# Two attention blocks and two mixture-of-experts blocks over 1024 tokens

A Trainium2 kernel in Tile, and a series of changes to it. Each change is traced through the code, then its result is given.

`Net` keeps the residual `x`, the accumulator `acc` and the transposed activations `hT` in SBUF while `attention0`, `experts0`, `attention1` and `experts1` run in turn. TensorE transposes and multiplies into PSUM tiles, most of them of tag `b1`, ScalarE and VectorE evacuate and normalise, and weights stream in through rotating pools. `experts1` serves 13 sparse experts through rows of a DRAM tile `self.slots`, with CAP = 336 rows read per expert, and the remaining experts densely. A `tc.If(full == 0)` chooses between `to_slots`, which scatter-adds results into the DRAM tile `self.sums` and reads them back, and `to_all`, which runs every sparse expert on all tokens. Traced tile dependencies order the engines, with pinned instructions and the manual edges of `behind` added in places.

## The inputs

The reference program's inputs, by name, type and shape:

~~~text
L0_attn_X: float32 [1, 1024, 256]
L0_attn_ln_w: float32 [256]
L0_attn_ln_b: float32 [256]
L0_attn_W_in: float32 [256, 768]
L0_attn_W_out: float32 [256, 256]
L0_ffn_Wg: float32 [8, 256, 256]
L0_ffn_Wu: float32 [8, 256, 256]
L0_ffn_Wd: float32 [8, 256, 256]
L0_ffn_Ga: float32 [2, 256, 64]
L0_ffn_Gb: float32 [2, 64, 256]
L0_ffn_Ua: float32 [2, 256, 64]
L0_ffn_Ub: float32 [2, 64, 256]
L0_ffn_Da: float32 [2, 256, 64]
L0_ffn_Db: float32 [2, 64, 256]
L0_ffn_Wr: float32 [256, 8]
L0_ffn_temperature: float32 [1]
L1_attn_Wq: float32 [256, 2048]
L1_attn_Wk: float32 [256, 2048]
L1_attn_Wv: float32 [256, 2048]
L1_attn_Wb: float32 [256, 16]
L1_attn_bb: float32 [16]
L1_attn_Wg: float32 [256, 2048]
L1_attn_Wo: float32 [2048, 256]
L1_attn_qconv_w: float32 [2048, 4]
L1_attn_qconv_b: float32 [2048]
L1_attn_kconv_w: float32 [2048, 4]
L1_attn_kconv_b: float32 [2048]
L1_attn_qn_w: float32 [128]
L1_attn_qn_b: float32 [128]
L1_attn_kn_w: float32 [128]
L1_attn_kn_b: float32 [128]
L1_ffn_gate_weight: float32 [16, 256]
L1_ffn_gate_up_weights: float32 [16, 352, 256]
L1_ffn_down_weights: float32 [16, 256, 176]
L1_ffn_shared_gate_up: float32 [704, 256]
L1_ffn_shared_down: float32 [256, 352]
~~~

## The kernel

This version passes the check below. Parts that the changes do not touch are left out, as marked.

~~~python
import math
from contextlib import ExitStack
import concourse.bass as bass
import concourse.tile as tile
from concourse import mybir
from concourse.masks import make_identity
from concourse._compat import with_exitstack
F32, I32, U32 = mybir.dt.float32, mybir.dt.int32, mybir.dt.uint32
AF = mybir.ActivationFunctionType
ALU = mybir.AluOpType
AX = mybir.AxisListType
PSUM = bass.MemoryType.PSUM
P = 128
T = 1024
TT = T // P
HALF = 512
D = 256
KC = D // P
EPS = 1e-5
H = 16
DH = 16
SLOT = 32
ROT = DH // 2
DK = 128
HG = 2
E0, F0, R0, NL = 8, 256, 64, 2
E1, F1, TOP1 = 16, 176, 4
FS = 2 * F1
SP1 = 13
CP, CT = 112, 3
CAP = CP * CT
SLOTS = SP1 * T
SPARE = 16 * T
FD = FS + (E1 - SP1) * F1
FG1 = 4
L1F = [(lo, min(FG1 * P, FD - lo)) for lo in range(0, FD, FG1 * P)]
FT = F1 - P
UP = 64
GW = 2 * P + UP + FT
SW = KC * GW + 2 * D
S3 = 3
XW, XID, XR = D, D + SP1, D + 16
TRASH = T + 3 * P
G_CENTER = 1.0 / math.e
G_LOWER = 0.5 - math.log(4.0 / 3.0)
G_UPPER = 0.5
C_LNW, C_LNB, C_QCW, C_KCW, C_QCB, C_KCB, C_QNW, C_QNB, C_KNW, C_KNB, C_ALL = (
    0, 2, 4, 68, 132, 148, 164, 165, 166, 167, 168,
)
class Net:
    def __init__(self, ctx, tc, a, out):
        self.tc, self.nc, self.a, self.out = tc, tc.nc, a, out
        nc = self.nc
        self.const = ctx.enter_context(tc.tile_pool(name="const", bufs=1))
        self.keep = ctx.enter_context(tc.tile_pool(name="keep", bufs=1))
        self.wpool = ctx.enter_context(tc.tile_pool(name="wts", bufs=2))
        self.small = ctx.enter_context(tc.tile_pool(name="small", bufs=4))
        self.row = ctx.enter_context(tc.tile_pool(name="row", bufs=3))
        self.dram = ctx.enter_context(tc.tile_pool(name="dram", bufs=1, space=bass.MemoryType.DRAM))
        self.x = self.keep.tile([P, TT, D], F32, name="x")
        self.acc = self.keep.tile([P, TT, D], F32, name="acc")
        self.hT = self.keep.tile([P, KC, T], F32, name="hT")
        xin = a["x"].rearrange("(t p) d -> p t d", p=P)
        def load_x(i):
            nc.sync.dma_start(out=self.x[:, 2 * i : 2 * i + 2, :], in_=xin[:, 2 * i : 2 * i + 2, :])
        self.load_x = load_x
        self.cp = self.const.tile([P, C_ALL], F32, name="cp")
# ... lines 68 to 70 left out
        self.ident = self.const.tile([P, P], F32, name="ident")
        make_identity(nc, self.ident)
        self.nhalf = self.const.tile([P, TT], F32, name="nhalf")
        nc.gpsimd.memset(self.nhalf, -0.5)
        self.mv0 = self.const.tile([P, TT, 2], F32, name="mv0")
        self.mvs = self.const.tile([P, 3, TT, 2], F32, name="mvs")
        self.rss = self.const.tile([P, 3, TT], F32, name="rss")
        self.norms = [0] * (TT // 2)
        self.rs0 = self.const.tile([P, TT], F32, name="rs0")
# ... lines 80 to 84 left out
        with tc.tile_pool(name="late", reuse_waits="tile", bufs=1) as late:
            self.w_out = late.tile([P, KC, D], F32, name="w_out")
            self.oT = late.tile([P, H * SLOT // P, T], F32, name="oT")
            with tc.tile_pool(name="awts", reuse_waits="tile", bufs=1) as aw:
                self.w_in = aw.tile([P, KC, 3 * D], F32, name="w_in")
                self.rope = aw.tile([P, TT, 3, ROT], F32, name="rope")
                nc.sync.dma_start(out=self.w_in, in_=a["w_in"].rearrange("(k p) f -> p k f", p=P))
                nc.sync.dma_start(out=self.rope, in_=a["rope"].rearrange("(t p) j c -> p t j c", p=P))
                self.low = aw.tile([NL * R0, 6, D], F32, name="low")
                self.attention0()
            self.experts0()
        with tc.tile_pool(name="route", reuse_waits="tile", bufs=1) as self.route:
# ... lines 97 to 112 left out
    def load_next(self, after=None):
# ... lines 114 to 117 left out
        w = self.wpool.tile([P, 3 * FG1 * D], F32, tag="w", name=f"w_{kind}_{g}")
        def put(at, n, *shape):
            v = w[:, at : at + n]
            if len(shape) == 2:
                return v.rearrange("p (a b) -> p a b", a=shape[0])
            return v.rearrange("p (a b c) -> p a b c", a=shape[0], b=shape[1])
# ... lines 124 to 162 left out
    def scales(self, srcs):
        nc = self.nc
        n = len(srcs)
        mv = self.small.tile([P, n, 2], F32, tag="mv", name="mv")
        for i, src in enumerate(srcs):
            st = self.small.tile([P, 6], F32, tag="st", name="st")
            nc.vector.bn_stats(st, src)
            nc.vector.bn_aggr(mv[:, i, :], st)
        ve, rs, nb = (self.small.tile([P, n], F32, tag=t, name=t) for t in ("ve", "rs", "nb"))
# ... lines 172 to 175 left out
    def pair(self, v, tp):
        return [v[:, 2 * tp + i, :] for i in range(2)]
    def pinned(self, ins):
        return self.tc.keep_in_program_order(ins)
    def turning(self, ps, tp, acc=None):
        nc, pinned = self.nc, self.pinned
        xs, accs = self.pair(self.x, tp), self.pair(self.acc, tp)
        def small(tag, *shape):
            return self.small.tile([P, 2, *shape], F32, tag=tag, name=tag)
        def stats(mv, i, src):
            st = self.small.tile([P, 6], F32, tag="st", name="st")
            pinned(nc.vector.bn_stats(st, src))
            pinned(nc.vector.bn_aggr(mv[:, i, :], st))
        def scale(mv, rs):
            ve = small("ve")
            pinned(nc.vector.tensor_scalar(ve, mv[:, :, 1], EPS, None, ALU.add))
            nc.gpsimd.tensor_tensor(rs, ve, self.nhalf[:, 0:2], ALU.pow)
# ... lines 193 to 216 left out
        else:
            h = self.row.tile([P, 2, D], F32, tag="h2", name="h")
# ... lines 219 to 225 left out
    SCALED, NORMED, PIECES = 5, 10, 12
    def turn(self, ps, h, tp):
        nc = self.nc
        pt = ps.tile([P, KC, 2, P], F32, tag="b1", name="pt")
        for i in range(2):
            for k in range(KC):
                nc.tensor.transpose(pt[:, k, i, :], h[:, i, k * P : (k + 1) * P], self.ident)
        nc.scalar.copy(
            self.hT[:, :, 2 * tp * P : (2 * tp + 2) * P], pt.rearrange("p k i t -> p k (i t)")
        )
    def turn_over(self, ps, tts):
        def take(t, n):
            for _ in range(n):
                next(t)
        t = self.turning(ps, tts[0] // 2)
        if tts[0] // 2 % 2 == 0:
            take(t, self.SCALED)
            self.first_pair = t
            return
        first = self.first_pair
        take(first, self.NORMED - self.SCALED)
        take(t, self.SCALED)
        take(first, self.PIECES - self.NORMED)
        take(t, self.PIECES - self.SCALED)
        for t in (first, t):
            self.todo.extend([None, None, lambda ps, t=t: t.send(ps)])
    def shifted(self):
        nc = self.nc
        lost = self.small.tile([P, 3, TT], F32, tag="lost", bufs=1, name="lost")
        shift = self.small.tile([P, TT], F32, tag="shift", bufs=1, name="shift")
        nc.gpsimd.tensor_tensor(lost, self.mvs[:, :, :, 0], self.rss, ALU.mult)
        nc.gpsimd.tensor_tensor(shift, lost[:, 0, :], lost[:, 1, :], ALU.add)
        nc.gpsimd.tensor_tensor(shift, shift, lost[:, 2, :], ALU.add)
        nc.gpsimd.tensor_scalar(shift, shift, -1.0, None, ALU.mult)
        for tt in range(TT):
            x = self.x[:, tt, :]
            self.pinned(nc.scalar.activation(x, x, AF.Identity, bias=shift[:, tt : tt + 1]))
    def catch_up(self, ps, n):
        while self.todo and n > 0:
            step = self.todo.pop(0)
            if step is not None:
                step(ps)
            n -= 1
    def turn_out(self, ps, tts):
        nc = self.nc
        rs, nb = self.scales([self.acc[:, tt, :] for tt in tts])
        outv = self.out.rearrange("(t p) d -> p t d", p=P)
        for i, tt in enumerate(tts):
            x, acc = self.x[:, tt, :], self.acc[:, tt, :]
            nc.scalar.activation(
                acc, acc, AF.Identity, scale=rs[:, i : i + 1], bias=nb[:, i : i + 1]
            )
            nc.vector.tensor_tensor(x, x, acc, ALU.add)
            nc.sync.dma_start(out=outv[:, tt, :], in_=x)
    def merged(self, ps):
        nc = self.nc
        views = self.loaded[0]
        for e in range(NL):
            r = slice(e * R0, (e + 1) * R0)
            for i in range(3):
                pl = ps.tile([P, KC, D], F32, tag="b1", name="pl")
# ... lines 287 to 294 left out
    def normed0(self, tts):
# ... lines 296 to 298 left out
        for i, tt in enumerate(tts):
            st = self.small.tile([P, 6], F32, tag="st", name="st")
            nc.vector.bn_stats(st, self.x[:, tt, :])
            nc.vector.bn_aggr(mv[:, i, :], st)
        ve, rsx = (self.small.tile([P, n], F32, tag=t, name=t) for t in ("ve0", "rsx0"))
# ... lines 304 to 306 left out
        for i, tt in enumerate(tts):
            xn = self.row0.tile([P, D], F32, tag="h", bufs=6, name="xn")
# ... lines 309 to 313 left out
    def normed_by_channel(self, tt, xn, ps):
        nc = self.nc
        pt = ps.tile([P, KC, P], F32, tag="b1", name="pt")
# ... lines 317 to 324 left out
    def project0(self, tt, ps, qk, va, rotate):
        nc = self.nc
        pq = ps.tile([P, 2 * D], F32, tag="b1", name="pq")
        pv = ps.tile([P, D], F32, tag="b1", name="pv")
# ... lines 329 to 336 left out
        ra = self.row0.tile([P, 2 * H, ROT], F32, tag="ra", bufs=2, name="ra")
        rb = self.row0.tile([P, 2 * H, ROT], F32, tag="rb", bufs=2, name="rb")
# ... lines 339 to 343 left out
        if rotate is not nc.vector:
            turn = self.row0.tile([P, 2 * H, ROT], F32, tag="rc", bufs=2, name="rc")
# ... lines 346 to 352 left out
    def attention0(self):
        nc, tc = self.nc, self.tc
        G = P // SLOT
        NG = H // G
        QT = TT // 2
        with ExitStack() as ctx:
            self.row0 = ctx.enter_context(tc.tile_pool(name="a_row", reuse_waits="tile", bufs=2))
            big = ctx.enter_context(tc.tile_pool(name="a_big", reuse_waits="tile", bufs=1))
            qkp = ctx.enter_context(tc.tile_pool(name="a_qk", reuse_waits="tile", bufs=2))
            pp = ctx.enter_context(tc.tile_pool(name="a_p", reuse_waits="tile", bufs=6))
            ps = ctx.enter_context(tc.tile_pool(name="a_ps", reuse_waits="tile", bufs=7, space=PSUM))
            pso = ctx.enter_context(tc.tile_pool(name="a_pso", reuse_waits="tile", bufs=1, space=PSUM))
            qk = big.tile([P, TT, 2, H, SLOT], F32, name="qk")
            va = big.tile([P, TT, H, SLOT], F32, name="va")
            oT = self.oT
            kT = big.tile([P, NG, T], F32, name="kT")
# ... lines 369 to 373 left out
            def turned(dst, g, j, hf):
                pt = ps.tile([P, QT, P], F32, tag="b1", name="pt")
                for i in range(QT):
                    s = qk[:, hf * QT + i, j, g * G : (g + 1) * G, :].rearrange("p h c -> p (h c)")
                    nc.tensor.transpose(pt[:, i, :], s, self.ident)
                nc.scalar.copy(dst, pt.rearrange("p a b -> p (a b)"))
            def rows(j):
                return slice(j * SLOT, (j + 1) * SLOT)
            def half(hf):
                return slice(hf * HALF, (hf + 1) * HALF)
# ... lines 384 to 386 left out
            def unsigned(n):
                qh, g = steps[n]
                raws[n] = qkp.tile([P, HALF], F32, tag="qT", bufs=2, name=f"qT_{qh}_{g}")
                turned(raws[n], g, 0, qh)
            def signed(n):
                qh, g = steps[n]
                ready[qh, g] = qkp.tile([P, HALF], F32, tag="qTm", name=f"qTm_{qh}_{g}")
                turned(ready[qh, g], g, 0, qh)
            def largest(first):
# ... lines 396 to 398 left out
                for n, (qh, g) in enumerate(steps):
                    raw = raws.pop(n)
                    pm = self.small.tile([P, QT, G, 2], F32, tag="pm", bufs=2, name="pm")
                    for s, (kh, tt, pair) in enumerate(order):
                        if n == 0 and s == len(order) // 2:
                            turned(kT[:, 0, half(1)], 0, 1, 1)
                        scs = [ps.tile([P, HALF], F32, tag="b1", name="sc") for _ in range(2)]
# ... lines 406 to 446 left out
            def attend(qh, g, alone):
                qm = ready.pop((qh, g))
                po = []
                def summed(st, pe):
                    def do(c):
                        if st == 0:
                            po.append(pso.tile([P, HALF], F32, tag="po", name="po"))
# ... lines 454 to 464 left out
                def score(sc, st, j):
                    nc.tensor.matmul(
                        sc, kT[rows(j), g, st * P : (st + 1) * P], qm[rows(j), :],
                        start=True, stop=True,
                    )
                scale = 1.0 / math.sqrt(DH)
                for st in range(TT):
                    pe = {}
                    pairs = list(reversed(range(G // 2)))
                    if alone():
                        scs = []
                        for pair in pairs:
                            pe[pair] = pp.tile([P, 2, HALF], F32, tag="pe", name="pe")
                            for i in range(2):
                                scs.append((pair, i, ps.tile([P, HALF], F32, tag="b1", name="sc")))
# ... lines 480 to 487 left out
                    for pair in pairs:
                        pe[pair] = pp.tile([P, 2, HALF], F32, tag="pe", name="pe")
                        for i in range(2):
                            sc = ps.tile([P, HALF], F32, tag="b1", name="sc")
# ... lines 492 to 500 left out
            def finished_slowly():
                for _ in range(6):
                    yield
                for tp in range(QT // 2):
                    cx = self.row.tile([P, 2, H, DH], F32, tag="h2", name="cx")
# ... lines 506 to 513 left out
                    def acc(i):
                        po = ps.tile([P, D], F32, tag="b1", name="po")
                        projected(2 * tp + i, cT[:, :, i, :], po)
# ... lines 517 to 519 left out
            def by_token(tt, dst, ps):
                pt = ps.tile([P, H, SLOT], F32, tag="b1", name="pt")
# ... lines 522 to 526 left out
                rec = self.small.tile([P, H, 1], F32, tag="rec", name="rec")
# ... lines 528 to 531 left out
            def by_channel(cx, ps):
                cx = cx.rearrange("p i h c -> p i (h c)")
                pc = ps.tile([P, KC, 2, P], F32, tag="b1", name="pc")
                for i in range(2):
                    for k in range(KC):
                        nc.tensor.transpose(pc[:, k, i, :], cx[:, i, k * P : (k + 1) * P], self.ident)
                cT = self.row.tile([P, KC, 2, P], F32, tag="cT", bufs=2, name="cT")
                nc.scalar.copy(cT, pc)
                return cT
# ... lines 541 to 551 left out
            def finished(qh):
                tps = range(qh * QT // 2, (qh + 1) * QT // 2)
                cxs = {}
                def one(tp, i, ps):
                    if i == 0:
                        cxs[tp] = self.row.tile([P, 2, H, DH], F32, tag="h2", name="cx")
                    by_token(2 * tp + i, cxs[tp][:, i, :, :], ps)
                def two(tp, ps):
                    cxs[tp] = by_channel(cxs[tp], ps)
                def three(tp, ps):
                    cT = cxs.pop(tp)
                    po = ps.tile([P, 2, D], F32, tag="b1", name="po")
                    for i in range(2):
                        projected(2 * tp + i, cT[:, :, i, :], po[:, i, :])
                    self.turn_over(ps, [2 * tp, 2 * tp + 1])
# ... lines 567 to 579 left out
            def project(tt):
                if tt + 1 < TT:
                    self.normed_by_channel(*xns[tt + 1], ps)
                self.project0(tt, ps, qk, va, nc.vector if tt < 6 else nc.gpsimd)
# ... lines 584 to 586 left out
            def beside():
# ... lines 588 to 596 left out
                ve = self.small.tile([P, TT], F32, tag="ve1", bufs=1, name="ve1")
# ... lines 598 to 602 left out
            def pull():
                nonlocal pulled
                pulled += 1
                return next(ahead)
# ... lines 607 to 630 left out
    def first_k(self, pool, sc, n, k):
        nc = self.nc
        sh = [P, TT, n]
        top = pool.tile([P, TT, 8], F32, name="top8")
# ... lines 635 to 637 left out
        within = pool.tile(sh, F32, name="within")
        nc.gpsimd.memset(within, 1.0)
        nc.gpsimd.memset(within[:, :, 0:1], 0.0)
        gt, eq, nth = (pool.tile(sh, F32, name=s) for s in ("gt", "eq", "nth"))
        more = pool.tile([P, TT, 1], F32, name="more")
# ... lines 643 to 653 left out
    def by_token(self, pool, ps, w, n):
        nc = self.nc
        wT = pool.tile([n, T], F32, name="wT")
        for hf in range(2):
            pt = ps.tile([n, 4, P], F32, tag="b1", name="pt")
            for i in range(4):
                nc.tensor.transpose(pt[:, i, :], w[:, hf * 4 + i, :], self.ident)
            nc.scalar.copy(wT[:, hf * HALF : (hf + 1) * HALF], pt.rearrange("n a b -> n (a b)"))
        return wT
    def logits(self, ps, wr, n):
        nc = self.nc
        pl = ps.tile([P, TT, n], F32, tag="b1", name="pl")
        for tt in range(TT):
            for k in range(KC):
                nc.tensor.matmul(
                    pl[:, tt, :], self.hT[:, k, tt * P : (tt + 1) * P], wr[:, k, :],
                    start=(k == 0), stop=(k == KC - 1),
                )
        return pl
    def in_dram(self, name, w, n):
        d = self.dram.tile([n, T], F32, name=name)
        self.nc.sync.dma_start(out=d, in_=w)
        return d
    def gated(self, ps, tmp, wg, wu, mid, m, hf, part=None):
# ... lines 678 to 682 left out
        pg = ps.tile([m, n], F32, tag="b1", name="pg")
        pu = ps.tile([m, n], F32, tag="b1", name="pu")
# ... lines 685 to 687 left out
        sg = tmp.tile([m, n], F32, tag="sg", name="sg")
        nc.scalar.activation(sg, pg, AF.Silu)
        nc.vector.tensor_tensor(mid, sg, pu, ALU.mult)
    def down(self, ps, pieces, first, hf=None, then=None):
        nc = self.nc
        begin, end = (0, TT) if hf is None else (hf * TT // 2, (hf + 1) * TT // 2)
        units = [list(range(tt, tt + 2)) for tt in range(begin, end, 2)]
        for tts in units:
            po = ps.tile([P, len(tts), D], F32, tag="b1", name="po")
            for i, tt in enumerate(tts):
                at = tt - begin
                for n, (left, right) in enumerate(pieces):
                    nc.tensor.matmul(
                        po[:, i, :], left[:, at * P : (at + 1) * P], right,
                        start=(n == 0), stop=(n == len(pieces) - 1),
                    )
            dst = self.acc[:, tts[0] : tts[-1] + 1, :]
            if first:
                nc.scalar.copy(dst, po)
            else:
                nc.vector.tensor_tensor(dst, dst, po, ALU.add)
            if then is not None:
                then(ps, tts)
    def experts(self, ps, tmp, midp, groups, route, weigh, then):
        nc = self.nc
        def start(g, tiles, hf):
            mid = midp.tile([P, len(tiles), HALF], F32, tag="mid", name=f"mid_{g}_{hf}")
            return g, tiles, hf, mid
        def gates(half, some=slice(None)):
            g, tiles, hf, mid = half
            for i, (wg, wu, right, m, row) in list(enumerate(tiles))[some]:
                self.gated(ps, tmp, wg, wu, mid[0:m, i, :], m, hf)
                self.catch_up(ps, 2)
                if g > 1:
                    weight(half, i)
        def weight(half, i):
            g, tiles, hf, mid = half
            m, row = tiles[i][3:]
            w = weigh(row, m)
            if w is not None:
                v = mid[0:m, i, :]
                nc.vector.tensor_tensor(v, v, w[0:m, hf * HALF : (hf + 1) * HALF], ALU.mult)
        def down(*parts):
            pieces = [
                (mid[0:m, i, :], right)
                for _, tiles, _, mid in parts
                for i, (wg, wu, right, m, row) in enumerate(tiles)
            ]
            g, _, hf, _ = parts[-1]
            last = g == len(groups) - 1
            self.down(ps, pieces, g == 0, hf, then if last else None)
            if hf == 1:
                self.load_next()
# ... lines 741 to 777 left out
    def experts0(self):
        nc, tc, a = self.nc, self.tc, self.a
        with ExitStack() as ctx:
            one = ctx.enter_context(tc.tile_pool(name="b_one", reuse_waits="tile", bufs=1))
            midp = ctx.enter_context(tc.tile_pool(name="b_mid", reuse_waits="tile", bufs=4))
            tmp = ctx.enter_context(tc.tile_pool(name="b_tmp", reuse_waits="tile", bufs=3))
            wp = ctx.enter_context(tc.tile_pool(name="b_w", reuse_waits="tile", bufs=4))
            ps = ctx.enter_context(tc.tile_pool(name="b_ps", reuse_waits="tile", bufs=8, space=PSUM))
            wr = one.tile([P, KC, E0], F32, name="wr")
            nc.sync.dma_start(out=wr, in_=a["e0_wr"].rearrange("(k p) e -> p k e", p=P))
            temp = one.tile([P, 1], F32, name="temp")
            nc.sync.dma_start(out=temp, in_=a["e0_t"].partition_broadcast(P))
            spreads = {}
            def route():
                w = self.router0(one, ps, wr, temp)
                yield
                spreads["all"] = self.in_dram("w0", self.by_token(one, ps, w, E0), E0)
                yield
            def weigh(row, m):
                if row not in spreads:
                    t = wp.tile([P, T], F32, tag="w", name="w")
                    nc.sync.dma_start(out=t, in_=spreads["all"][row, :].partition_broadcast(P))
                    spreads[row] = t
                return spreads[row]
            def group(g):
                wg, wu, wd = self.loaded.pop(0)
                return [
                    (
                        lambda k, e=e, f=f: wg[:, e * KC + k, f * P : (f + 1) * P],
                        lambda k, e=e, f=f: wu[:, e * KC + k, f * P : (f + 1) * P],
                        wd[:, e * KC + f, :], P, 2 * g + e,
                    )
                    for e in range(2) for f in range(F0 // P)
                ]
            groups = [lambda g=g: group(g) for g in range(E0 // 2)]
            self.experts(ps, tmp, midp, groups, route(), weigh, self.turn_over)
    def router0(self, one, ps, wr, temp):
        nc = self.nc
        sh = [P, TT, E0]
        def new(name, shape=sh):
            return one.tile(shape, F32, name=name)
# ... lines 819 to 833 left out
        def normed(v, s):
            nc.vector.tensor_scalar(s, s, 1e-8, None, ALU.max)
            nc.vector.reciprocal(s, s)
            nc.vector.tensor_tensor(v, v, s.to_broadcast(sh), ALU.mult)
        def total(v, name):
            s = new(name, [P, TT, 1])
            nc.vector.tensor_reduce(s, v, AX.X, ALU.add)
            return s
# ... lines 842 to 853 left out
    def attention1(self):
        nc, tc, a = self.nc, self.tc, self.a
        C = P
        NC = T // C
        with ExitStack() as ctx:
            one = ctx.enter_context(tc.tile_pool(name="c_one", reuse_waits="tile", bufs=1))
            sp = ctx.enter_context(tc.tile_pool(name="c_st", reuse_waits="tile", bufs=9))
            ps = ctx.enter_context(tc.tile_pool(name="c_ps", reuse_waits="tile", bufs=4, space=PSUM))
            ps2 = ctx.enter_context(tc.tile_pool(name="c_ps2", reuse_waits="tile", bufs=2, space=PSUM))
            idr = one.tile([P, NC, C], F32, name="idr")
            nc.vector.tensor_copy(idr, self.ident.unsqueeze(1).to_broadcast([P, NC, C]))
            wb = one.tile([P, KC, H], F32, name="wb")
            nc.sync.dma_start(out=wb, in_=a["wb"].rearrange("(k p) h -> p k h", p=P))
            bb = one.tile([H, 1], F32, name="bb")
            nc.sync.dma_start(out=bb, in_=a["bb"].unsqueeze(1))
            btok = one.tile([P, NC, H], F32, name="btok")
            rows = self.dram.tile([2, H, T], F32, name="rows")
            two = ctx.enter_context(tc.tile_pool(name="c_two", reuse_waits="tile", bufs=2))
            beta, decay, begin, prod = (
                two.tile([H, NC, C], F32, tag=t, name=s)
                for t, s in (("y", "beta"), ("qg", "decay"), ("sn", "begin"), ("gate", "prod"))
            )
            def flat(v):
                return v.rearrange("h c t -> h (c t)")
            def shares(hf):
                c = slice(hf * HALF, (hf + 1) * HALF)
                pb = ps.tile([H, HALF], F32, tag="b1", name="pb")
                for k in range(KC):
                    nc.tensor.matmul(
                        pb, wb[:, k, :], self.hT[:, k, c], start=(k == 0), stop=(k == KC - 1)
                    )
                nc.scalar.activation(flat(beta)[:, c], pb, AF.Sigmoid, bias=bb)
            nc.gpsimd.memset(begin, 0.0)
            def decays(hf):
                n = slice(hf * NC // 2, (hf + 1) * NC // 2)
                pt = ps.tile([P, NC // 2, H], F32, tag="b1", name="pt")
# ... lines 890 to 902 left out
            def column(at):
                return self.cp[:, at : at + 1]
            def convolved(h, hh, w, cw, cb, nw, nb, z):
                px = ps2.tile([P, T], F32, tag="x2", name="px")
                y = two.tile([P, T], F32, tag="y", name="y")
# ... lines 908 to 934 left out
                st = self.small.tile([P, NC, 6], F32, tag="st8", name="st8")
                for hf in range(2):
                    pt = ps.tile([P, 4, P], F32, tag="b1", name="pt")
# ... lines 938 to 943 left out
                def new(name):
                    return self.small.tile([P, NC], F32, tag=name, name=name)
# ... lines 946 to 956 left out
                sn = two.tile([P, NC, P], F32, tag="sn", name="sn")
# ... lines 958 to 963 left out
                for hf in range(2):
                    pt = ps.tile([P, 4, P], F32, tag="b1", name="pt")
# ... lines 966 to 973 left out
            def begin_group(g):
                wq, wk, wv, wg, wo = self.loaded.pop(0)
                og = two.tile([P, HG, T], F32, tag="og", name="og")
                vb = two.tile([P, NC, HG, DK], F32, tag="vb", name="vb")
                groups[g] = (wq, wk, wv, wg, wo, og, vb)
            def values(g):
                wv, vb = groups[g][2], groups[g][6]
                for n in range(0, NC, 2):
                    pv = ps.tile([P, 2, HG, DK], F32, tag="b1", name="pv")
# ... lines 983 to 996 left out
            def enter(h):
# ... lines 998 to 1001 left out
                kn = two.tile([P, T], F32, tag="kn", name="kn")
                qn = two.tile([P, T], F32, tag="qn", name="qn")
                dec = two.tile([P, NC, C], F32, tag="dec", name="dec")
                spread = two.tile([P, 2, T], F32, tag="spread", name="spread")
                gate = two.tile([P, T], F32, tag="gate", name="gate")
# ... lines 1007 to 1010 left out
                def gated(hf):
                    c = slice(hf * HALF, (hf + 1) * HALF)
                    pg = ps.tile([P, HALF], F32, tag="b1", name="pg")
                    for k in range(KC):
                        nc.tensor.matmul(
                            pg, wg[:, k, hh * DK : (hh + 1) * DK], self.hT[:, k, c],
                            start=(k == 0), stop=(k == KC - 1),
                        )
                    nc.scalar.activation(gate[:, c], pg, AF.Silu)
# ... lines 1020 to 1062 left out
            def tok(n):
                return slice(n * C, (n + 1) * C)
            def attend(h):
# ... lines 1066 to 1068 left out
                qg = two.tile([P, T], F32, tag="qg", name="qg")
# ... lines 1070 to 1072 left out
                def chunks(hf):
                    return enumerate(range(hf * 4, hf * 4 + 4))
                def by_token(hf):
                    pk = ps.tile([P, 4, DK], F32, tag="b1", name="pk")
                    for i, n in chunks(hf):
                        nc.tensor.transpose(pk[:, i, :], kn[:, tok(n)], self.ident)
                    ke = kes[hf] = two.tile([P, 4, DK], F32, tag="ke", name="ke")
                    nc.vector.tensor_tensor(
                        ke, pk, dec[:, hf * 4 : hf * 4 + 4, C - 1 : C].to_broadcast([P, 4, DK]), ALU.mult
                    )
                def within(hf):
                    nonlocal state
                    psc = ps.tile([P, 4, C], F32, tag="b1", name="psc")
                    for i, n in chunks(hf):
                        nc.tensor.matmul(psc[:, i, :], kn[:, tok(n)], qn[:, tok(n)], start=True, stop=True)
                    pr = prs[hf] = two.tile([P, 4, C], F32, tag="pr", name="pr")
                    nc.vector.tensor_tensor(pr, psc, dec[:, hf * 4 : hf * 4 + 4, :], ALU.mult)
                    pkv = ps.tile([P, 4, DK], F32, tag="b1", name="pkv")
# ... lines 1091 to 1096 left out
                    for i, n in chunks(hf):
                        if n == NC - 1:
                            continue
                        new = sp.tile([P, DK], F32, tag="state", name="state")
# ... lines 1101 to 1108 left out
                def gathered(hf):
                    po = ps.tile([P, 4, C], F32, tag="b1", name="po")
# ... lines 1111 to 1123 left out
                if h == H - 1:
# ... lines 1125 to 1134 left out
                    sums = [ps2.tile([P, 2, HALF], F32, tag="x2", name="sums") for _ in range(2)]
# ... lines 1136 to 1157 left out
                if hh == HG - 1:
                    groups.pop(g)
                    self.down(ps, [(og[:, i, :], wo[:, i, :]) for i in range(HG)], g == 0)
                    self.load_next()
                yield
# ... lines 1163 to 1172 left out
    def ways(self):
        nc = self.nc
        def new(name, *shape, dtype=F32):
            return self.route.tile([P, *shape], dtype, name=name)
        self.hrow = new("hrow", TT, XR)
        self.earlier, self.ones = new("earlier", P), new("ones", P)
        self.base = new("base", E1)
        self.blank = new("blank", CT, XR)
        self.slots = self.dram.tile([SLOTS, XR], F32, name="slots")
        self.sums = self.dram.tile([TRASH, D], F32, name="sums")
        nc.gpsimd.memset(self.ones, 1.0)
        nc.gpsimd.affine_select(
            out=self.earlier, in_=self.ones, compare_op=ALU.is_ge, fill=0.0, base=-1,
            pattern=[[1, P]], channel_multiplier=-1,
        )
        nc.gpsimd.iota(
            self.base, [[-T, E1]], base=SPARE, channel_multiplier=0,
            allow_small_or_imprecise_dtypes=True,
        )
        nc.gpsimd.memset(self.blank, 0.0)
        for i in range(CT):
            nc.gpsimd.iota(
                self.blank[:, i, XID : XID + 1].bitcast(I32), [[0, 1]], base=T + i * P,
                channel_multiplier=1,
            )
        nc.gpsimd.memset(self.hrow[:, :, XW:XR], 0.0)
        for tt in range(TT):
            nc.gpsimd.iota(
                self.hrow[:, tt, XID : XID + 1].bitcast(I32), [[0, 1]], base=tt * P,
                channel_multiplier=1,
            )
    def slot_rows(self, e):
        return self.slots[e * T : e * T + CAP, :].rearrange("(i p) c -> p i c", p=CP)
    def empty(self, n):
        nc = self.nc
        if n < SP1:
            self.pinned(nc.sync.dma_start(out=self.slot_rows(n), in_=self.blank[0:CP, :, :]))
        if 0 <= n - 2 < TRASH // P:
            self.pinned(
                nc.sync.dma_start(out=self.sums[(n - 2) * P : (n - 1) * P, :], in_=self.blank[:, 0, 0:D])
            )
    def experts1(self):
        nc, tc, a = self.nc, self.tc, self.a
        with ExitStack() as ctx:
            def pool(name, bufs, **more):
                return ctx.enter_context(tc.tile_pool(name=name, reuse_waits="tile", bufs=bufs, **more))
            one, midp, tmp, wp = pool("d_one", 1), pool("d_mid", 1), pool("d_tmp", 3), pool("d_w", 1)
            sw, xsp, tp_, sp, small = (
                pool("d_sw", 2), pool("d_xs", 3), pool("d_xt", 2), pool("d_s", 3), pool("d_small", 2)
            )
            ps = pool("d_ps", 8, space=PSUM)
            wr = one.tile([P, KC, E1], F32, name="wr")
            nc.sync.dma_start(out=wr, in_=a["e1_wrT"].rearrange("(k p) e -> p k e", p=P))
            rems = [one.tile([P, CAP], F32, name=f"rem_{i}") for i in range(3)]
            for r in rems:
                nc.gpsimd.memset(r, 0.0)
            triples = {}
            def load(t):
                lo, n = t * S3, min(S3, SP1 - t * S3)
                w = sw.tile([P, S3, SW], F32, tag="sw", name=f"sw_{t}")
                nc.sync.dma_start(
                    out=w[:, 0:n, :], in_=a["e1_s"][lo : lo + n].rearrange("e p c -> p e c")
                )
                triples[t] = w
            def weights(e):
                w = triples[e // S3][:, e % S3, :]
                return (
                    w[:, 0 : KC * GW].rearrange("p (k f) -> p k f", k=KC),
                    w[:, KC * GW :].rearrange("p (f d) -> p f d", f=2),
                )
            def behind(ins, others):
                for name in others:
                    info = mybir.DependencyInfo(mybir.DependencyClass.Sync, mybir.DependencyReason.DATA)
                    tc.add_manual_dep(ins.ins, name, info, reason="the same rows")
            w = one.tile([P, TT, E1], F32, name="w")
            chosen = one.tile([P, TT, E1], F32, name="chosen")
            within = one.tile([P, TT, E1], F32, name="within")
            nc.gpsimd.memset(within, 1.0)
            nc.gpsimd.memset(within[:, :, 0:1], 0.0)
            place = one.tile([P, TT, TOP1], I32, name="place")
            counts = one.tile([P, 2, E1], F32, name="counts")
            def routed(hf):
                n = slice(hf * TT // 2, (hf + 1) * TT // 2)
                N = TT // 2
                sh = [P, N, E1]
                def new(name, *shape):
                    return small.tile([P, N, *shape], F32, tag=name, name=name)
                v, c = w[:, n, :], chosen[:, n, :]
                pl = ps.tile(sh, F32, tag="b1", name="pl")
# ... lines 1262 to 1290 left out
                pr = ps.tile(sh, F32, tag="b1", name="pr")
# ... lines 1292 to 1332 left out
            def crowded():
                pc = ps.tile([P, E1], F32, tag="b1", name="pc")
                for hf in range(2):
                    nc.tensor.matmul(pc, self.ones, counts[:, hf, :], start=(hf == 0), stop=(hf == 1))
                most = one.tile([P, 1], F32, name="most")
                nc.vector.tensor_reduce(most, pc[:, 0:SP1], AX.X, ALU.max)
                over = one.tile([P, 1], I32, name="over")
# ... lines 1340 to 1345 left out
            def spreads():
                n = E1 - SP1
                wT = one.tile([n, T], F32, name="wT")
                for hf in range(2):
                    pt = ps.tile([n, 4, P], F32, tag="b1", name="pt")
# ... lines 1351 to 1354 left out
                for lo in range(FS // P * P, FD, P):
                    m = min(P, FD - lo)
                    t = wp.tile([P, T], F32, name=f"w_{lo}")
                    if lo < FS:
                        nc.gpsimd.memset(t[0 : FS - lo, :], 1.0)
                    for e in range(n):
                        p0, p1 = max(FS + e * F1 - lo, 0), min(FS + (e + 1) * F1 - lo, m)
                        if p0 < p1:
                            nc.sync.dma_start(out=t[p0:p1, :], in_=d[e, :].partition_broadcast(p1 - p0))
                    spread[lo] = t
            tiles = []
            def group(g):
                gT, uT, dT = self.loaded.pop(0)
                begin, rows = L1F[g]
                for i in range(-(-rows // P)):
                    lo = begin + i * P
                    m = min(P, begin + rows - lo)
                    tiles.append((
                        lambda k, i=i, m=m: gT[:, k, i * P : i * P + m],
                        lambda k, i=i, m=m: uT[:, k, i * P : i * P + m],
                        dT[0:m, i, :], m, lo,
                    ))
            group(0)
            mids = [
                midp.tile([P, -(-FD // P), HALF], F32, name=f"mid_{hf}") for hf in range(2)
            ]
            def gates(i, hf, part=None):
                wg, wu, right, m, lo = tiles[i]
                self.gated(ps, tmp, wg, wu, mids[hf][0:m, i, :], m, hf, part)
# ... lines 1384 to 1390 left out
            for i in range(FG1, len(tiles)):
# ... lines 1392 to 1402 left out
            for hf in range(2):
                for i, (wg, wu, right, m, lo) in enumerate(tiles):
                    if lo in spread:
# ... lines 1406 to 1408 left out
                        )
                self.down(
                    ps, [(mids[hf][0:m, i, :], right) for i, (wg, wu, right, m, lo) in enumerate(tiles)],
                    True, hf,
                )
            def silu_times(g, pg, pu, mid):
                nc.scalar.activation(g, pg, AF.Silu)
                nc.vector.tensor_tensor(mid, g, pu, ALU.mult)
            def gated(e, right, n, mid, rem):
                wg, _ = weights(e)
                outs = []
                for lo, m in ((0, P), (P, P), (2 * P, UP + FT)):
                    p = ps.tile([m, n], F32, tag="b1", name="pe")
                    for k in range(KC):
                        nc.tensor.matmul(
                            p, wg[:, k, lo : lo + m], right(k), start=(k == 0), stop=(k == KC - 1)
                        )
                    outs.append(p)
                g = sp.tile([P, 2, CAP], F32, tag="g", name="g")
                silu_times(g[:, 0, 0:n], outs[0], outs[1], mid)
                r = slice(UP, UP + FT)
                silu_times(g[r, 1, 0:n], outs[2][0:FT, :], outs[2][r, :], rem[r, 0:n])
            def to_slots():
                rows, turned, inner, added = {}, {}, {}, {}
                def fetch(e):
                    rows[e] = xsp.tile([CP, CT, XR], F32, tag="xs", name="xs")
                    nc.sync.dma_start(out=rows[e], in_=self.slot_rows(e))
                def turn(e):
                    xT = turned[e] = tp_.tile([P, KC, CAP], F32, tag="xT", name="xT")
                    for k in range(KC):
                        pt = ps.tile([P, CAP], F32, tag="b1", name="pt")
                        for i in range(CT):
                            nc.tensor.transpose(
                                pt[:, i * CP : (i + 1) * CP], rows[e][:, i, k * P : (k + 1) * P],
                                self.ident[0:CP, 0:CP],
                            )
                        if k == 0:
                            nc.scalar.copy(xT[:, k, :], pt)
                        else:
                            nc.vector.tensor_copy(xT[:, k, :], pt)
                def middle(e):
                    mid = sp.tile([P, CAP], F32, tag="mid", name="mid")
                    inner[e] = mid, rems[e % 3]
                    xT = turned.pop(e)
                    gated(e, lambda k: xT[:, k, :], CAP, mid, rems[e % 3])
                def out(e):
                    xs, wd = rows.pop(e), weights(e)[1]
                    ys = sp.tile([CP, CT, D], F32, tag="ys", name="ys")
                    for lo in range(0, CT, 2):
                        n = min(2, CT - lo)
                        po = ps.tile([CP, n, D], F32, tag="b1", name="po")
                        for i in range(n):
                            c = slice((lo + i) * CP, (lo + i + 1) * CP)
                            for f in range(2):
                                nc.tensor.matmul(
                                    po[:, i, :], inner[e][f][:, c], wd[:, f, :],
                                    start=(f == 0), stop=(f == 1),
                                )
# ... lines 1467 to 1471 left out
                    for i in range(CT):
                        sent = nc.gpsimd.indirect_dma_start(
                            out=self.sums[:, :],
                            out_offset=bass.IndirectOffsetOnAxis(
                                ap=xs[:, i, XID : XID + 1].bitcast(U32), axis=0
# ... lines 1477 to 1480 left out
                        tc.declare_no_dep(
                            sent.ins, group=f"added_{e}", reason="an expert has a token once"
                        )
                        tc.add_to_no_dep_group(f"added_{e}", sent.ins)
                        behind(sent, added.get(e - 1, ()))
                        added.setdefault(e, []).append(sent.ins.name)
                for i in range(2):
                    load(i)
                    fetch(i)
                turn(0)
                for e in range(SP1):
                    if e + 1 < SP1:
                        turn(e + 1)
                    middle(e)
                    if e > 0:
                        out(e - 1)
                    if e + 2 < SP1:
                        fetch(e + 2)
                    if e > 0:
                        if e % S3 == 0 and (e // S3 + 1) * S3 < SP1 :
                            load(e // S3 + 1)
                out(SP1 - 1)
                got = self.hT.rearrange("p k t -> p (k t)").rearrange("p (t d) -> p t d", d=D)
                for tp in range(TT // 2):
                    tts = [2 * tp, 2 * tp + 1]
                    v = got[:, 2 * tp : 2 * tp + 2, :]
                    read = nc.sync.dma_start(
                        out=v, in_=self.sums[2 * tp * P : (2 * tp + 2) * P, :].rearrange("(t p) d -> p t d", p=P)
                    )
                    behind(read, added[SP1 - 1])
# ... lines 1511 to 1513 left out
            def to_all():
                for e in range(SP1):
                    if e % S3 == 0:
                        load(e // S3)
                    wd = weights(e)[1]
                    for q in range(TT // 2):
                        n = 2 * P
                        mid = sp.tile([P, CAP], F32, tag="mid", name="mid")
                        rem = rems[(TT // 2 * e + q) % 3]
                        gated(e, lambda k: self.hT[:, k, q * n : (q + 1) * n], n, mid[:, 0:n], rem)
                        for i in range(2):
                            tt = 2 * q + i
                            po = ps.tile([P, D], F32, tag="b1", name="po")
                            for f, left in enumerate((mid, rem)):
                                nc.tensor.matmul(
                                    po, left[:, i * P : (i + 1) * P], wd[:, f, :],
                                    start=(f == 0), stop=(f == 1),
                                )
                            acc = self.acc[:, tt, :]
                            nc.vector.scalar_tensor_tensor(
                                acc, po, self.hrow[:, tt, XW + e : XW + e + 1], acc, ALU.mult, ALU.add
                            )
                for tp in range(TT // 2):
                    self.turn_out(ps, [2 * tp, 2 * tp + 1])
            with tc.If(full == 0, preferred_fallthrough_block=True) as fits:
                to_slots()
            with fits.Else():
                to_all()
@with_exitstack
def sandwich_kernel(ctx: ExitStack, tc: tile.TileContext, a, out):
    Net(ctx, tc, a, out)
# ... lines 1545 to 1557 left out
    def swap(v):
        return v.transpose(0, 2, 1)
    def by_channel(v):
        return v.reshape(H, DK, -1).transpose(1, 0, 2).reshape(DK, -1)
# ... lines 1562 to 1600 left out
def kernel(**inputs):
# ... lines 1602 to 1605 left out
    aps = {
        k: nc.dram_tensor(f"in_{k}", v.shape, mybir.dt.from_np(v.dtype), kind="ExternalInput").ap()
        for k, v in arrays.items()
    }
    out = nc.dram_tensor("out_y", (T, D), F32, kind="ExternalOutput").ap()
# ... lines 1611 to 1615 left out
~~~

## The check

Each version is built for the chip and then run in the instruction-level simulator with its race detector on. The run must end, and the outputs must be finite and agree with the reference within bounds. A version can fail by a data race (a PSUM bank conflict among them), a semaphore race, a deadlock, NaN or inf, wrong values, a read of memory that it has not written, or a refusal by the build. The simulator fills memory that was never written with NaN and refuses most reads of bytes that still belong to an earlier tile. Tile gives a tile its slot at its first write; tiles of one tag take their slots in the order in which the code first writes them, while other ready work may be reordered; a deadlock over slots is found when the kernel is built.

## Change 1, to the kernel above

~~~diff
--- before.py
+++ after.py
@@ -29,8 +29,8 @@
 SP1 = 13
 CP, CT = 112, 3
 CAP = CP * CT
-SLOTS = SP1 * T
-SPARE = 16 * T
+SLOTS = SP1 * CAP
+SPARE = 8192
 FD = FS + (E1 - SP1) * F1
 FG1 = 4
 L1F = [(lo, min(FG1 * P, FD - lo)) for lo in range(0, FD, FG1 * P)]
@@ -1186,7 +1186,7 @@
             pattern=[[1, P]], channel_multiplier=-1,
         )
         nc.gpsimd.iota(
-            self.base, [[-T, E1]], base=SPARE, channel_multiplier=0,
+            self.base, [[-CAP, E1]], base=SPARE, channel_multiplier=0,
             allow_small_or_imprecise_dtypes=True,
         )
         nc.gpsimd.memset(self.blank, 0.0)
@@ -1202,15 +1202,13 @@
                 channel_multiplier=1,
             )
     def slot_rows(self, e):
-        return self.slots[e * T : e * T + CAP, :].rearrange("(i p) c -> p i c", p=CP)
+        return self.slots[e * CAP : (e + 1) * CAP, :].rearrange("(i p) c -> p i c", p=CP)
     def empty(self, n):
         nc = self.nc
         if n < SP1:
-            self.pinned(nc.sync.dma_start(out=self.slot_rows(n), in_=self.blank[0:CP, :, :]))
+            nc.sync.dma_start(out=self.slot_rows(n), in_=self.blank[0:CP, :, :])
         if 0 <= n - 2 < TRASH // P:
-            self.pinned(
-                nc.sync.dma_start(out=self.sums[(n - 2) * P : (n - 1) * P, :], in_=self.blank[:, 0, 0:D])
-            )
+            nc.sync.dma_start(out=self.sums[(n - 2) * P : (n - 1) * P, :], in_=self.blank[:, 0, 0:D])
     def experts1(self):
         nc, tc, a = self.nc, self.tc, self.a
         with ExitStack() as ctx:
@@ -1240,10 +1238,6 @@
                     w[:, 0 : KC * GW].rearrange("p (k f) -> p k f", k=KC),
                     w[:, KC * GW :].rearrange("p (f d) -> p f d", f=2),
                 )
-            def behind(ins, others):
-                for name in others:
-                    info = mybir.DependencyInfo(mybir.DependencyClass.Sync, mybir.DependencyReason.DATA)
-                    tc.add_manual_dep(ins.ins, name, info, reason="the same rows")
             w = one.tile([P, TT, E1], F32, name="w")
             chosen = one.tile([P, TT, E1], F32, name="chosen")
             within = one.tile([P, TT, E1], F32, name="within")
@@ -1388,6 +1382,8 @@
                 self.catch_up(ps, 3)
             routed(0)
             group(1)
+            for t in range(2):
+                load(t)
             for i in range(FG1, len(tiles)):
                 gates(i, 0)
                 self.catch_up(ps, 2)
@@ -1429,7 +1425,7 @@
                 r = slice(UP, UP + FT)
                 silu_times(g[r, 1, 0:n], outs[2][0:FT, :], outs[2][r, :], rem[r, 0:n])
             def to_slots():
-                rows, turned, inner, added = {}, {}, {}, {}
+                rows, turned, inner = {}, {}, {}
                 def fetch(e):
                     rows[e] = xsp.tile([CP, CT, XR], F32, tag="xs", name="xs")
                     nc.sync.dma_start(out=rows[e], in_=self.slot_rows(e))
@@ -1482,11 +1478,8 @@
                             sent.ins, group=f"added_{e}", reason="an expert has a token once"
                         )
                         tc.add_to_no_dep_group(f"added_{e}", sent.ins)
-                        behind(sent, added.get(e - 1, ()))
-                        added.setdefault(e, []).append(sent.ins.name)
-                for i in range(2):
-                    load(i)
-                    fetch(i)
+                for e in range(2):
+                    fetch(e)
                 turn(0)
                 for e in range(SP1):
                     if e + 1 < SP1:
@@ -1504,16 +1497,15 @@
                 for tp in range(TT // 2):
                     tts = [2 * tp, 2 * tp + 1]
                     v = got[:, 2 * tp : 2 * tp + 2, :]
-                    read = nc.sync.dma_start(
+                    nc.sync.dma_start(
                         out=v, in_=self.sums[2 * tp * P : (2 * tp + 2) * P, :].rearrange("(t p) d -> p t d", p=P)
                     )
-                    behind(read, added[SP1 - 1])
                     acc = self.acc[:, 2 * tp : 2 * tp + 2, :]
                     nc.vector.tensor_tensor(acc, acc, v, ALU.add)
                     self.turn_out(ps, tts)
             def to_all():
                 for e in range(SP1):
-                    if e % S3 == 0:
+                    if e % S3 == 0 and e // S3 not in triples:
                         load(e // S3)
                     wd = weights(e)[1]
                     for q in range(TT // 2):
@@ -1535,8 +1527,11 @@
                             )
                 for tp in range(TT // 2):
                     self.turn_out(ps, [2 * tp, 2 * tp + 1])
+            before = dict(triples)
             with tc.If(full == 0, preferred_fallthrough_block=True) as fits:
                 to_slots()
+            triples.clear()
+            triples.update(before)
             with fits.Else():
                 to_all()
 @with_exitstack
~~~

The change packs the expert slots at a stride of CAP, unpins the blanking writes, drops the `behind` dependencies, and loads two weight triples ahead of the `tc.If`. Two things are to be checked: whether the `sw` tiles of triples 0 and 1 can serve both branches with two buffers, and whether the scatter-adds into `self.sums` and the reads after them stay ordered across experts.

Triples 0 and 1 are first written by `load(t)` after `group(1)`, outside the `tc.If`, and pool `d_sw` has two buffers. In `to_slots`, `load(e // S3 + 1)` at e = 3 writes triple 2 and needs one of those slots. But `triples.update(before)` and `e // S3 not in triples` make `to_all` read the same two tiles: triple 0 for e = 0..2, triple 1 for e = 3..5. A slot returns only after every reader, and these readers stand in the `Else`.

So triple 2 waits for a slot, both slots wait for `to_all`, `to_all` waits for the If to be over, and the If contains the load of triple 2. `middle(6)` lacks its weights, `out(5)` follows it in tag `b1`, and the `xs` rows of experts 5, 6 and 7 hold all three buffers against `fetch(8)`.

`added_{e}` exempts only one expert's CT = 3 sends from one another; whether the order of the scatter-adds across experts survives without `behind` is left open. The circle over slots stops the build.

Verdict: it deadlocks.

Result: the version deadlocked.

~~~text
DeadlockException: Deadlock detected!
Tile sw_2_8595 (needed by I-8596, InstDMACopy from kernel.py::1231) is waiting for a slot of tag 'sw' of pool 'd_sw' (bufs=2); all of that tag's slots are held by sw_0_8076, sw_1_8078.
Tile xs_8742 (needed by I-8743, InstDMACopy from kernel.py::1431) is waiting for a slot of tag 'xs' (without tag= or offset=, a tile's tag is its name) of pool 'd_xs' (bufs=3); all of that tag's slots are held by xs_8593, xs_8644, xs_8693.
If the tiles on a line above must be live at the same time, raise bufs= for their tag or give some of them another tag.
  line 1606, in kernel: with tile.TileContext(nc) as tc:
~~~

## Change 2, to the kernel above

~~~diff
--- before.py
+++ after.py
@@ -1186,7 +1186,7 @@
             pattern=[[1, P]], channel_multiplier=-1,
         )
         nc.gpsimd.iota(
-            self.base, [[-T, E1]], base=SPARE, channel_multiplier=0,
+            self.base, [[-CAP, E1]], base=SPARE, channel_multiplier=0,
             allow_small_or_imprecise_dtypes=True,
         )
         nc.gpsimd.memset(self.blank, 0.0)
@@ -1202,7 +1202,7 @@
                 channel_multiplier=1,
             )
     def slot_rows(self, e):
-        return self.slots[e * T : e * T + CAP, :].rearrange("(i p) c -> p i c", p=CP)
+        return self.slots[e * CAP : (e + 1) * CAP, :].rearrange("(i p) c -> p i c", p=CP)
     def empty(self, n):
         nc = self.nc
         if n < SP1:
~~~

The change sets the stride between experts' slot regions to CAP in both the `self.base` iota and `slot_rows`, leaving SLOTS and SPARE as they are. Two things are to be checked: whether the places derived from `self.base` are the rows that `slot_rows(e)` names, and whether rows that a crowded expert writes past its CAP rows are never used by `to_slots`.

The iota gives `self.base` the entries SPARE − 336·e, so entry e lies 336·e below `SPARE`; `slot_rows(e)` begins at `e * CAP` = 336·e. Before the diff both distances were 1024·e, so the two move together. Entry 15 is 16384 − 5040 = 11344, still positive. The thirteen regions cover rows 0 to 4367 of 13312, and `empty` and `fetch` both go through `slot_rows`, with CP·CT = 336 rows each. The distances 4368, 4704 and 5040 of the dense experts 13 to 15 were at or past the end of `self.slots` and now lie inside it, but behind these regions, in rows that no `fetch` reads.

An expert with more than 336 tokens now runs into the next expert's rows, which a stride of 1024 excluded. `to_slots` already read only 336 rows per expert, so it already relied on `tc.If(full == 0)` to keep larger counts out, and neither the test nor `CAP` changes. `to_all` reads `self.hT` and `self.hrow` and names neither `self.slots` nor `self.sums`. Up to 336 tokens, positions 0 to 335 stay in their own region. Even row 4032 + 1023 = 5055 lies inside `self.slots`, so an overrun damages only rows that `to_all` never reads.

Verdict: it passes the check.

Result: the version passed the check.

## Change 3, to the kernel above

~~~diff
--- before.py
+++ after.py
@@ -1202,7 +1202,7 @@
                 channel_multiplier=1,
             )
     def slot_rows(self, e):
-        return self.slots[e * T : e * T + CAP, :].rearrange("(i p) c -> p i c", p=CP)
+        return self.slots[e * CAP : (e + 1) * CAP, :].rearrange("(i p) c -> p i c", p=CP)
     def empty(self, n):
         nc = self.nc
         if n < SP1:
@@ -1240,10 +1240,6 @@
                     w[:, 0 : KC * GW].rearrange("p (k f) -> p k f", k=KC),
                     w[:, KC * GW :].rearrange("p (f d) -> p f d", f=2),
                 )
-            def behind(ins, others):
-                for name in others:
-                    info = mybir.DependencyInfo(mybir.DependencyClass.Sync, mybir.DependencyReason.DATA)
-                    tc.add_manual_dep(ins.ins, name, info, reason="the same rows")
             w = one.tile([P, TT, E1], F32, name="w")
             chosen = one.tile([P, TT, E1], F32, name="chosen")
             within = one.tile([P, TT, E1], F32, name="within")
@@ -1388,6 +1384,8 @@
                 self.catch_up(ps, 3)
             routed(0)
             group(1)
+            for t in range(2):
+                load(t)
             for i in range(FG1, len(tiles)):
                 gates(i, 0)
                 self.catch_up(ps, 2)
@@ -1429,7 +1427,7 @@
                 r = slice(UP, UP + FT)
                 silu_times(g[r, 1, 0:n], outs[2][0:FT, :], outs[2][r, :], rem[r, 0:n])
             def to_slots():
-                rows, turned, inner, added = {}, {}, {}, {}
+                rows, turned, inner = {}, {}, {}
                 def fetch(e):
                     rows[e] = xsp.tile([CP, CT, XR], F32, tag="xs", name="xs")
                     nc.sync.dma_start(out=rows[e], in_=self.slot_rows(e))
@@ -1482,11 +1480,8 @@
                             sent.ins, group=f"added_{e}", reason="an expert has a token once"
                         )
                         tc.add_to_no_dep_group(f"added_{e}", sent.ins)
-                        behind(sent, added.get(e - 1, ()))
-                        added.setdefault(e, []).append(sent.ins.name)
-                for i in range(2):
-                    load(i)
-                    fetch(i)
+                for e in range(2):
+                    fetch(e)
                 turn(0)
                 for e in range(SP1):
                     if e + 1 < SP1:
@@ -1504,10 +1499,9 @@
                 for tp in range(TT // 2):
                     tts = [2 * tp, 2 * tp + 1]
                     v = got[:, 2 * tp : 2 * tp + 2, :]
-                    read = nc.sync.dma_start(
+                    nc.sync.dma_start(
                         out=v, in_=self.sums[2 * tp * P : (2 * tp + 2) * P, :].rearrange("(t p) d -> p t d", p=P)
                     )
-                    behind(read, added[SP1 - 1])
                     acc = self.acc[:, 2 * tp : 2 * tp + 2, :]
                     nc.vector.tensor_tensor(acc, acc, v, ALU.add)
                     self.turn_out(ps, tts)
~~~

The change gives `slot_rows` a stride of CAP, removes `behind` and its calls, and loads two weight triples before the branch instead of inside `to_slots`. Two things are to be checked: whether the rows that `slot_rows(e)` names are those that places derived from `self.base` fill, and whether the scatter-adds into `self.sums` and the later reads remain ordered.

`self.base` still steps by `-T`: entry e lies 1024·e below `SPARE`. `slot_rows(e)` now begins at 336·e, so for e = 1 it names rows 336 to 671 while the places are spaced for row 1024. That is a fault of values, met only when the kernel runs. The scatter-adds all write the tile `self.sums`, and `added_{e}` exempts one expert's CT = 3 sends from one another; whether the order between experts survives without `behind` is left open.

Pool `d_sw` has two buffers, and `load(t)` now fills both, with triples 0 and 1, before the `tc.If`. The If is scheduled as one discrete unit, so slots taken outside and read inside come back only after it. Inside, `load(e // S3 + 1)` at e = 3 must write triple 2. That write waits for a slot, both slots wait for the If to be over, and the If cannot be over without the write.

`middle(6)` then lacks weights, `out(5)` stands behind it in tag `b1`, and `xs` rows 5, 6 and 7 keep `fetch(8)` out. The build meets this circle before any value exists.

Verdict: it deadlocks.

Result: the version deadlocked.

~~~text
DeadlockException: Deadlock detected!
Tile sw_2_8595 (needed by I-8596, InstDMACopy from kernel.py::1233) is waiting for a slot of tag 'sw' of pool 'd_sw' (bufs=2); all of that tag's slots are held by sw_0_8076, sw_1_8078.
Tile xs_8742 (needed by I-8743, InstDMACopy from kernel.py::1433) is waiting for a slot of tag 'xs' (without tag= or offset=, a tile's tag is its name) of pool 'd_xs' (bufs=3); all of that tag's slots are held by xs_8593, xs_8644, xs_8693.
If the tiles on a line above must be live at the same time, raise bufs= for their tag or give some of them another tag.
  line 1605, in kernel: with tile.TileContext(nc) as tc:
~~~

## Change 4, to the kernel above

~~~diff
--- before.py
+++ after.py
@@ -1504,10 +1504,9 @@
                 for tp in range(TT // 2):
                     tts = [2 * tp, 2 * tp + 1]
                     v = got[:, 2 * tp : 2 * tp + 2, :]
-                    read = nc.sync.dma_start(
+                    nc.sync.dma_start(
                         out=v, in_=self.sums[2 * tp * P : (2 * tp + 2) * P, :].rearrange("(t p) d -> p t d", p=P)
                     )
-                    behind(read, added[SP1 - 1])
                     acc = self.acc[:, 2 * tp : 2 * tp + 2, :]
                     nc.vector.tensor_tensor(acc, acc, v, ALU.add)
                     self.turn_out(ps, tts)
~~~

The change removes the manual dependency of the final reads of `self.sums` on the last expert's scatter-adds. Two things are to be checked: whether each read into `got` waits for all CT scatter-adds of the last expert despite their no-dependency group, and whether the earlier experts' additions have landed in `self.sums` before those reads.

Each scatter-add of expert 12 has `out=self.sums[:, :]`, the whole tile, and is issued from GpSimd; each final read takes 256 rows of that tile and is issued from `nc.sync`. Only the sends are passed to `tc.declare_no_dep` and `tc.add_to_no_dep_group`, under `added_12`. The read is in no group, so it keeps a traced read-after-write dependency on at least the last of the CT = 3 sends, which all overlap its rows. The exemption holds among the three sends, whose rows differ because "an expert has a token once".

For the earlier experts, `behind(sent, added.get(e - 1, ()))` is untouched. It gives each of the 36 sends of experts 1 to 12 three edges of class `Sync`, one per send of expert e − 1. The Trainium skill's page "DMA: Bandwidth & Descriptors" states that the full completion increment means the data has landed, and that on SWDGE all 16 engines post it, each after every earlier write from that engine, so the last send's full count covers the sends issued before it. So when the three sends of expert 12 are complete, those of expert 11 were complete before them, and so on down to expert 0. The removed edges repeated an order that the read's traced dependency and the sends' completion already give.

Verdict: it passes the check.

Result: the version passed the check.

## Change 5, to the kernel above

~~~diff
--- before.py
+++ after.py
@@ -1206,11 +1206,9 @@
     def empty(self, n):
         nc = self.nc
         if n < SP1:
-            self.pinned(nc.sync.dma_start(out=self.slot_rows(n), in_=self.blank[0:CP, :, :]))
+            nc.sync.dma_start(out=self.slot_rows(n), in_=self.blank[0:CP, :, :])
         if 0 <= n - 2 < TRASH // P:
-            self.pinned(
-                nc.sync.dma_start(out=self.sums[(n - 2) * P : (n - 1) * P, :], in_=self.blank[:, 0, 0:D])
-            )
+            nc.sync.dma_start(out=self.sums[(n - 2) * P : (n - 1) * P, :], in_=self.blank[:, 0, 0:D])
     def experts1(self):
         nc, tc, a = self.nc, self.tc, self.a
         with ExitStack() as ctx:
~~~

The change issues the two blanking DMAs in `empty` without `self.pinned`, so that they are no longer held in program order. Two things are to be checked: whether each region `slot_rows(n)` is blanked before token rows are scattered into `self.slots`, and whether every row of `self.sums` is zeroed before the first scatter-add reaches it.

The first DMA of `empty` writes `self.slot_rows(n)`, part of the tile `self.slots`, from `self.blank`. `self.pinned` calls `tc.keep_in_program_order`, which bears only on the order in which an engine's instructions are scheduled; the write itself is traced with or without it. `empty` puts the DMA in no exempt group. A later scatter into those rows keeps its write-after-write wait, and `fetch(e)` keeps its read-after-write wait on the same rows.

The second DMA zeroes one of `TRASH // P` = 11 pieces of `self.sums`, for n = 2 to 12, rows 0 to 1407. Each scatter-add names `out=self.sums[:, :]` and so overlaps all 11. Its group `added_{e}` holds one expert's sends and no blanking write, so it waits for the zeroes. The blanking goes through `nc.sync` and the adds through GpSimd, so completion waits, not a queue, give this order.

The new freedom closes no circle: both DMAs need only `self.blank`, filled in `ways` by a memset and iotas, and their targets are DRAM tiles whose names, and so whose tags, are their own, so neither waits for another tile's slot.

Verdict: it passes the check.

Result: the version passed the check.
